# A change to a kernel

A Trainium2 kernel in raw Bass. Each change is traced through the code before it is run; then its result is given, and at the end why.

## The inputs

From the reference program:

~~~python
kernel_name = 'mk_lm_tower_d1_tok_ids1024_r4_de65ca'
~~~

The reference program's inputs, by name, type and shape:

~~~text
x: int32 [128, 128]
L0_tok_weight: float32 [32000, 256]
L0_attn_W_qkv: float32 [256, 768]
L0_attn_qn_w: float32 [256]
L0_attn_kn_w: float32 [256]
L0_attn_W_out: float32 [256, 256]
L0_attn_b_out: float32 [256]
L0_ffn_w_gate: int32 [768, 256]
L0_ffn_w_up: int32 [768, 256]
L0_ffn_w_down: int32 [256, 768]
~~~

## The kernel

This version passes the check below. Parts that the changes do not touch are left out, as marked.

~~~python
from contextlib import ExitStack
import concourse.bass as bass
from concourse import mybir
ALU = mybir.AluOpType
ACT = mybir.ActivationFunctionType
F32 = mybir.dt.float32
F16 = mybir.dt.float16
BF16 = mybir.dt.bfloat16
I32 = mybir.dt.int32
U32 = mybir.dt.uint32
AX_X = mybir.AxisListType.X
P = 128
TILES = 2
BLOCK = 32
HEAD = 16
W_SCALE = 32.0
MAX_VAL = 448.0
MIN_POW = 2.0 ** -6
TO_ULP = 1.5 * 2.0 ** 20
EXPONENT = 0x7F800000
INT8 = 127.0
EPS_LN = 1e-5
EPS_RMS = 1e-6
EPS_DEN = 1e-6
class Group:
    def __init__(self, pair, offset):
        self.pair, self.offset = pair, offset
    def plus(self, n):
        return Group(self.pair, self.offset + n)
    @property
    def slot(self):
        return self.offset % 2
    @property
    def first(self):
        return isinstance(self.pair, int) and self.offset == 0
    def past(self, n):
        return not isinstance(self.pair, int) or self.offset >= n
    def count(self, per, done=0):
        return self.pair * (2 * per) + (self.offset * per + done)
    def slot_count(self, per, done=0):
        return self.pair * per + (self.offset // 2 * per + done)
def lm_tower(nc, tokens, table, w_qkv, qn_w, kn_w, norm_cols, w_out, b_out, w_gate, w_up, w_down, out):
    N, B = tokens.shape
    VOCAB, D = table.shape
    HID = w_gate.shape[1]
    NG = B // TILES
    C = D // P
    J = HID // P
    NB = TILES * D // BLOCK
    HC = P // HEAD
    TOK = TILES * P
    HB = 3
    KVW = P + HC
    assert J % HB == 0 and N == P and D == 256 and TILES == 2 and B % TILES == 0 and HID % P == 0
    ctx = ExitStack()
    with ctx:
        def sb(name, shape, dt):
            return ctx.enter_context(nc.sbuf_tensor(name, shape, dt))
        def ps(name, shape):
            return ctx.enter_context(nc.psum_tensor(name, shape, F32))
        def sem(name):
            return ctx.enter_context(nc.semaphore(name))
# ... lines 63 to 81 left out
        ones_col = sb("ones_col", [P, 1], F32)
# ... lines 83 to 104 left out
        xn = sb("xn", [P, TILES * D], F32)
        x_parts = sb("x_parts", [P, 2, C, TILES, P], F16)
# ... lines 107 to 113 left out
        q_sq = sb("q_sq", [P, C, TOK], F32)
        q_sum = sb("q_sum", [P, TOK], F32)
        q_var = sb("q_var", [P, TILES], F32)
        q_eps = sb("q_eps", [P, TILES], F32)
        kv = sb("kv", [P, TILES, C, KVW], F32)
        den = sb("den", [P, TILES, C, HC], F32)
        rec = sb("rec", [P, TILES, C, HC], F32)
        on = sb("on", [P, TILES, D], F32)
        o_parts = sb("o_parts", [P, 2, C, TILES, P], F16)
# ... lines 123 to 128 left out
        yn = sb("yn", [P, TILES * D], F32)
        y_parts = sb("y_parts", [P, 2, C, TILES, P], F16)
# ... lines 131 to 137 left out
        ps_q = ps("ps_q", [P, 2 * D])
        ps_p = ps("ps_p", [P, 2 * D])
# ... lines 140 to 143 left out
        ps_o = [ps_s, ps_k[1]]
# ... lines 145 to 150 left out
        SET_POOL = 8
# ... lines 152 to 179 left out
        xh_done = sem("xh_done")
        xl_done = sem("xl_done")
# ... lines 182 to 188 left out
        qr_done = sem("qr_done")
        qsq_done = sem("qsq_done")
        qsum_done = sem("qsum_done")
        qss_done = sem("qss_done")
        qvar_done = sem("qvar_done")
        qeps_done = sem("qeps_done")
        kvps_done = sem("kvps_done")
        kv_done = sem("kv_done")
        o_done = sem("o_done")
        den_done = sem("den_done")
        rec_done = sem("rec_done")
        on_done = sem("on_done")
        ot_landed = sem("ot_landed")
        oh_done = sem("oh_done")
        ol_done = sem("ol_done")
        proj_done = sem("proj_done")
        h1_done = sem("h1_done")
# ... lines 206 to 209 left out
        yn_done = sem("yn_done")
        yt_landed = sem("yt_landed")
        yh_done = sem("yh_done")
        yl_done = sem("yl_done")
# ... lines 214 to 218 left out
        down_done = sem("down_done")
        res_done = sem("res_done")
        stored = [sem(f"stored_{s}") for s in range(2)]
        out_v = out.rearrange("(g t p) d -> g p t d", t=TILES, p=P)
        def parts(ap):
            v = ap.rearrange("p (n c t) e -> p n c (t e)", n=2, c=C)
            return v[:, 0], v[:, 1]
        def by_chunk(ap):
            return ap.rearrange("p (t c e) -> p c t e", t=TILES, c=C)
        blocks = lambda ap: ap.rearrange("p (b e) -> p b e", e=BLOCK)
        def spread(ap):
            return ap.unsqueeze(2).to_broadcast([P, NB, BLOCK])
        FIRST_LOOP, LAST_LOOP = 3, NG - 5
        PAIRS = (LAST_LOOP - FIRST_LOOP + 1) // 2
        def run(eng, step):
            for g in range(-4, FIRST_LOOP):
                step(Group(0, g), True, g + 3 >= 0, g + 2 >= 0, g + 1 >= 0, g >= 0, g >= 1)
            with eng.Fori(0, PAIRS) as pair:
                for o in range(2):
                    step(Group(pair, FIRST_LOOP + o), True, True, True, True, True, True)
            for g in range(FIRST_LOOP + 2 * PAIRS, NG + 1):
                step(Group(0, g), g + 4 < NG, g + 3 < NG, g + 2 < NG, g + 1 < NG, g < NG, True)
        block = ctx.enter_context(nc.Block())
        @block.sync
        def _(sp):
            sp.dma_start(idx_all[:, :], tokens).then_inc(idx_landed, 16)
            sp.dma_start(norm_row[:, 0, :], qn_w.partition_broadcast(P)).then_inc(small_landed, 16)
            sp.dma_start(norm_row[:, 1, :], kn_w.partition_broadcast(P)).then_inc(small_landed, 16)
            sp.dma_start(norm_col[:, :, :], norm_cols).then_inc(small_landed, 16)
            sp.dma_start(bias_row[:, :], b_out.partition_broadcast(P)).then_inc(small_landed, 16)
            sp.dma_start(wqkv_f[:, :, :], w_qkv.rearrange("(c p) n -> p c n", p=P)).then_inc(wqkv_landed, 16)
            for t in range(TILES):
                sp.wait_ge(rows_landed[0][t], 16)
            sp.dma_start(wout_f[:, :, :], w_out.rearrange("(c p) n -> p c n", p=P)).then_inc(wout_landed, 16)
            sp.dma_start(gate_i[:, :, :], w_gate.rearrange("(c p) n -> p c n", p=P)).then_inc(ffn_landed, 16)
            sp.dma_start(up_i[:, :, :], w_up.rearrange("(c p) n -> p c n", p=P)).then_inc(ffn_landed, 16)
            sp.dma_start(down_i[:, :, :], w_down.rearrange("(j p) n -> p j n", p=P)).then_inc(ffn_landed, 16)
            def transpose(dst, src, landed):
                sp.sem_inc(transposing, 1)
                sp.dma_start_transpose(dst[:, :, :], src[:, :, :, :, :].rearrange("p n c t e -> p (n c t e)")
                                       ).then_inc(landed, 16)
            def step(g, load, quant, norm, attn, ffn, tail):
                q, a, f, b = g.plus(2), g.plus(1), g, g.plus(-1)
                if ffn:
                    sp.wait_ge(yl_done, f.count(1, 1))
                    transpose(y_t, y_parts, yt_landed)
                if norm:
                    sp.wait_ge(xl_done, q.count(1, 1))
                    transpose(x_t, x_parts, xt_landed)
                if attn:
                    sp.wait_ge(ol_done, a.count(1, 1))
                    transpose(o_t, o_parts, ot_landed)
                if tail:
                    sp.wait_ge(res_done, b.count(1, 1))
                    row = b.count(1)
                    src = result[:, b.slot, :].rearrange("p (t d) -> p t d", t=TILES)
                    if isinstance(row, int):
                        dst = out_v[row]
                    else:
                        dst = out_v[bass.ds(row, 1)].rearrange("g p t d -> (g p) t d")
                    sp.dma_start(dst, src).then_inc(stored[b.slot], 16)
            run(sp, step)
            for s in range(2):
                sp.wait_ge(stored[s], 16 * (NG // 2))
        @block.gpsimd
        def _(pool):
            pool.memset(heads[:, :, :], 1.0).then_inc(set_pool, 1)
            pool.memset(ones_col[:, :], 1.0).then_inc(set_pool, 1)
            pool.memset(minus_half[:, :], -0.5).then_inc(set_pool, 1)
            pool.memset(plus_half[:, :], 0.5).then_inc(set_pool, 1)
            pool.memset(eps_ln[:, :], EPS_LN).then_inc(set_pool, 1)
            pool.memset(eps_k[:, :], EPS_RMS * W_SCALE ** 2).then_inc(set_pool, 1)
            pool.wait_ge(set_pool, 6)
            pool.affine_select(out=heads[:, :, :], in_=heads[:, :, :], compare_op=ALU.is_ge, fill=0.0,
                               base=0, pattern=[[-HEAD, HC], [0, HEAD]], channel_multiplier=1).then_inc(set_pool, 1)
            pool.wait_ge(set_pool, 7)
            pool.affine_select(out=heads[:, :, :], in_=heads[:, :, :], compare_op=ALU.is_ge, fill=0.0,
                               base=HEAD - 1, pattern=[[HEAD, HC], [0, HEAD]], channel_multiplier=-1).then_inc(set_pool, 1)
            pool.wait_ge(idx_landed, 16)
            def step(g, load, quant, norm, attn, ffn, tail):
                m, n, q, a, f, b = g.plus(4), g.plus(3), g.plus(2), g.plus(1), g, g.plus(-1)
                def low_part(fg, j):
                    pool.wait_ge(hh_done, fg.count(J, j + 1))
                    pool.tensor_tensor(hid_l[:, j, :], hid[:, j % HB, :], hid_h[:, j, :],
                                       ALU.subtract).then_inc(hl_done, 1)
                def gather(t):
                    pool.indirect_dma_start(
                        raw[:, m.slot, t * D:(t + 1) * D], None, table,
                        bass.IndirectOffsetOnAxis(ap=idx_now[:, m.slot, t:t + 1].bitcast(U32), axis=0),
                    ).then_inc(rows_landed[m.slot][t], 16)
                if norm:
                    pool.wait_ge(grid_done, q.count(1, 1))
                    if q.past(2):
                        pool.wait_ge(h1_done, q.count(1, -1))
                    pool.tensor_tensor(blocks(h0[:, q.slot, :]), blocks(grid[:, :]), spread(scale[:, :]),
                                       ALU.mult).then_inc(h0_done, 1)
                if load:
                    cols = m.count(TILES)
# ... lines 317 to 320 left out
                    for t in range(TILES):
                        if m.past(2):
                            pool.wait_ge(rows_landed[m.slot][t], m.slot_count(16))
                    pool.tensor_copy(idx_now[:, m.slot, :], src).then_inc(idx_staged, 1)
                if ffn:
                    pool.wait_ge(mv2_done, f.count(TILES, TILES))
# ... lines 327 to 372 left out
                if quant:
                    pool.wait_ge(magic_done, n.count(1, 1))
                    pool.tensor_tensor(shifted[:, :], xs[:, :], magic[:, :], ALU.add).then_inc(shifted_done, 1)
                if ffn:
                    low_part(f, 2)
                    low_part(f, 3)
                if quant:
                    pool.wait_ge(shifted_done, n.count(1, 1))
                    if n.past(1):
                        pool.wait_ge(h0_done, n.count(1))
                    pool.tensor_tensor(grid[:, :], shifted[:, :], magic[:, :], ALU.subtract).then_inc(grid_done, 1)
                if ffn:
                    low_part(f, 4)
            run(pool, step)
        @block.scalar
        def _(act):
            for c in range(C):
                act.wait_ge(wqkv_scaled, 2 * c + 2)
                act.activation(wqkv_h[:, c, :], wqkv_f[:, c, :], ACT.Copy).then_inc(wqkv_high, 1)
            act.wait_ge(wout_landed, 16)
            act.activation(wout_h[:, :, :], wout_f[:, :, :], ACT.Copy, scale=W_SCALE).then_inc(wout_high, 1)
            def step(g, load, quant, norm, attn, ffn, tail):
                q, a, f, b = g.plus(2), g.plus(1), g, g.plus(-1)
                def k_square(t):
                    act.wait_ge(kvp_done, a.count(TILES, t + 1))
                    act.activation(sq_junk[:, t, :], ps_k[t][:, 0:D], ACT.Square, scale=D ** -0.5,
                                   accum_out=k_ssq[:, t:t + 1]).then_inc(ssq_done, 1)
                def k_relu_tile(t):
                    if a.past(1):
                        act.wait_ge(kvps_done, a.count(TILES, t + 1 - TILES))
                    act.activation(k_relu[:, t, :], ps_k[t][:, 0:D], ACT.Relu).then_inc(kr_done, 1)
                def v_tile(t):
                    act.wait_ge(beta_done, a.count(1, 1))
                    act.activation(v_aug[:, t, :, 0:P], ps_k[t][:, D:2 * D].rearrange("p (c e) -> p c e", c=C),
                                   ACT.Copy, scale=v_aug[:, t, 0, P:P + 1]).then_inc(v_done, 1)
                def hidden(j):
                    act.wait_ge(gu_done, f.count(J, j + 1))
                    if f.past(1) or j >= 2:
                        act.wait_ge(hid_done, f.count(J, j + 1 - 2))
                    act.activation(sg[:, j % 2, :], ps_g[j % 2][:, 0, :], ACT.Silu,
                                   scale=1.0 / INT8).then_inc(sg_done, 1)
                def high_part(fg, j):
                    act.wait_ge(hid_done, fg.count(J, j + 1))
                    if fg.past(1):
                        act.wait_ge(down_done, fg.count(J, j + 1 - J))
                    act.activation(hid_h[:, j, :], hid[:, j % HB, :], ACT.Copy).then_inc(hh_done, 1)
                if attn:
                    k_square(0)
                if tail:
                    high_part(b, 5)
                if attn:
                    k_relu_tile(0)
                    k_square(1)
                    k_relu_tile(1)
                if ffn:
                    act.wait_ge(yn_done, f.count(TILES, TILES))
                    if f.past(1):
                        act.wait_ge(yt_landed, f.count(16))
                        act.wait_ge(gu_done, f.count(J))
                    act.activation(y_parts[:, 0], by_chunk(yn[:, :]), ACT.Copy).then_inc(yh_done, 1)
                if attn:
                    act.wait_ge(q_done, a.count(1, 1))
                    if a.past(1):
                        act.wait_ge(o_done, a.count(TILES))
                    act.activation(q_relu[:, :, :], ps_q[:, :].rearrange("p (c n) -> p c n", c=C),
                                   ACT.Relu).then_inc(qr_done, 1)
                    v_tile(0)
                    v_tile(1)
                    if a.past(1):
                        act.wait_ge(qsum_done, a.count(1))
                    act.activation(q_sq[:, :, :], ps_q[:, :].rearrange("p (c n) -> p c n", c=C),
                                   ACT.Square).then_inc(qsq_done, 1)
                    if a.first:
                        act.wait_ge(ffn_landed, 48)
                        act.activation(gate_w[:, :, :], gate_i[:, :, :], ACT.Copy).then_inc(ffn_w_ready, 1)
                        act.activation(up_w[:, :, :], up_i[:, :, :], ACT.Copy).then_inc(ffn_w_ready, 1)
                        act.activation(down_w[:, :, :], down_i[:, :, :], ACT.Copy).then_inc(ffn_w_ready, 1)
                if norm:
                    act.wait_ge(xn_done, q.count(TILES, TILES))
                    if q.past(1):
                        act.wait_ge(xt_landed, q.count(16))
                        act.wait_ge(q_done, q.count(1))
                    act.activation(x_parts[:, 0], by_chunk(xn[:, :]), ACT.Copy).then_inc(xh_done, 1)
                if ffn:
                    hidden(0)
                if attn:
                    act.wait_ge(on_done, a.count(TILES, TILES))
                    if a.past(1):
                        act.wait_ge(ot_landed, a.count(16))
                        act.wait_ge(proj_done, a.count(1))
                    act.activation(o_parts[:, 0], by_chunk(on[:, :, :].rearrange("p t d -> p (t d)")),
                                   ACT.Copy).then_inc(oh_done, 1)
                if ffn:
                    high_part(f, 0)
                    hidden(1)
                    high_part(f, 1)
                    hidden(2)
                    hidden(3)
                    high_part(f, 2)
                    hidden(4)
                    high_part(f, 3)
# ... lines 474 to 477 left out
        def _(dve):
            done = [0]
            def chain(ins):
                done[0] += 1
                ins.then_inc(set_dve, 1)
                dve.wait_ge(set_dve, done[0])
# ... lines 484 to 489 left out
            def scale_wqkv(c):
                dve.wait_ge(wqkv_landed, 16)
                dve.tensor_tensor(wqkv_f[:, c, 0:2 * D], wqkv_f[:, c, 0:2 * D],
                                  sign_row[:, :, :].rearrange("p a d -> p (a d)"), ALU.mult).then_inc(wqkv_scaled, 1)
                dve.tensor_scalar(wqkv_f[:, c, 2 * D:3 * D], wqkv_f[:, c, 2 * D:3 * D], W_SCALE, None,
                                  ALU.mult).then_inc(wqkv_scaled, 1)
            def low_weights():
                for c in range(C):
                    dve.wait_ge(wqkv_high, c + 1)
                    dve.tensor_tensor(wqkv_l[:, c, :], wqkv_f[:, c, :], wqkv_h[:, c, :],
                                      ALU.subtract).then_inc(wqkv_low, 1)
                dve.wait_ge(wout_high, 1)
                dve.scalar_tensor_tensor(wout_l[:, :, :], wout_f[:, :, :], W_SCALE, wout_h[:, :, :],
                                         ALU.mult, ALU.subtract).then_inc(wout_low, 1)
            def masks():
                dve.wait_ge(set_pool, SET_POOL)
                for c in range(C):
                    dve.tensor_scalar(kv_mask[:, c, :], heads[:, :, :].rearrange("p h e -> p (h e)"),
                                      norm_abs[:, c:c + 1], None, ALU.mult).then_inc(masks_ready, 1)
                    dve.tensor_scalar(sum_mask[:, c, :], heads[:, :, 0], norm_abs[:, c:c + 1], None,
                                      ALU.mult).then_inc(masks_ready, 1)
            def step(g, load, quant, norm, attn, ffn, tail):
                n, q, a, f, b = g.plus(3), g.plus(2), g.plus(1), g, g.plus(-1)
                def hidden(fg, j):
                    dve.wait_ge(sg_done, fg.count(J, j + 1))
                    if fg.past(1) or j >= HB:
                        dve.wait_ge(hl_done, fg.count(J, j + 1 - HB))
                    dve.scalar_tensor_tensor(hid[:, j % HB, :], ps_g[j % 2][:, 1, :], 0.5 / INT8, sg[:, j % 2, :],
                                             ALU.mult, ALU.mult).then_inc(hid_done, 1)
                def kv_out(t):
                    if a.first and t == 0:
                        dve.wait_ge(masks_ready, 2 * C)
                    dve.wait_ge(kvps_done, a.count(TILES, t + 1))
                    if a.past(1):
                        dve.wait_ge(o_done, a.count(TILES, t + 1 - TILES))
                    src = ps_kv[t][:, 0:C * (P + 1)].rearrange("p (c e) -> p c e", c=C)
                    dve.tensor_tensor(kv[:, t, :, 0:P], src[:, :, 0:P], kv_mask[:, :, :], ALU.mult).then_inc(kv_done, 1)
                    dve.tensor_tensor(kv[:, t, :, P:KVW], src[:, :, P:P + 1].to_broadcast([P, C, HC]),
                                      sum_mask[:, :, :], ALU.mult).then_inc(kv_done, 1)
                def normalise():
                    dve.wait_ge(qeps_done, a.count(1, 1))
                    for t in range(TILES):
                        dve.wait_ge(o_done, a.count(TILES, t + 1))
                        src = ps_o[t][:, 0:C * KVW].rearrange("p (c e) -> p c e", c=C)
                        dve.tensor_scalar(den[:, t, :, :], src[:, :, P:KVW], q_eps[:, t:t + 1], None,
                                          ALU.add).then_inc(den_done, 1)
                    for t in range(TILES):
                        dve.wait_ge(den_done, a.count(TILES, t + 1))
                        dve.reciprocal(rec[:, t, :, :], den[:, t, :, :]).then_inc(rec_done, 1)
                    if a.past(1):
                        dve.wait_ge(ol_done, a.count(1))
                    for t in range(TILES):
                        dve.wait_ge(rec_done, a.count(TILES, t + 1))
                        src = ps_o[t][:, 0:C * KVW].rearrange("p (c e) -> p c e", c=C)
                        dve.tensor_tensor(on[:, t, :].rearrange("p (c h e) -> p c h e", c=C, h=HC),
                                          src[:, :, 0:P].rearrange("p c (h e) -> p c h e", h=HC),
                                          rec[:, t, :, :].unsqueeze(3).to_broadcast([P, C, HC, HEAD]),
                                          ALU.mult).then_inc(on_done, 1)
                if ffn:
                    dve.wait_ge(proj_done, f.count(1, 1))
                    dve.wait_ge(bias_done, f.count(1, 1))
                    dve.scalar_tensor_tensor(h1[:, f.slot, :], ps_p[:, :], W_SCALE ** -2, h0[:, f.slot, :],
                                             ALU.mult, ALU.add).then_inc(h1_done, 1)
                    dve.wait_ge(h1_done, f.count(1, 1))
                    for t in range(TILES):
                        dve.bn_stats(stats2[:, t, :], h1[:, f.slot, t * D:(t + 1) * D]).then_inc(stats2_done, 1)
                    if f.past(1):
# ... lines 557 to 567 left out
                    dve.wait_ge(stats1_done, q.count(TILES, TILES))
                    dve.sem_inc(seen, 1)
                    for t in range(TILES):
                        dve.bn_aggr(mv1[:, t, :], stats1[:, t, :]).then_inc(mv1_done, 1)
                    if q.first:
                        masks()
                if ffn:
                    dve.wait_ge(rstd2_done, f.count(1, 1))
                    if f.past(1):
                        dve.wait_ge(yh_done, f.count(1))
                        dve.wait_ge(yl_done, f.count(1))
                    for t in range(TILES):
                        dve.tensor_scalar(yn[:, t * D:(t + 1) * D], h1[:, f.slot, t * D:(t + 1) * D],
                                          mv2[:, t, 0:1], rstd2[:, t:t + 1], ALU.subtract,
                                          ALU.mult).then_inc(yn_done, 1)
                    dve.wait_ge(yh_done, f.count(1, 1))
                    dve.tensor_tensor(y_parts[:, 1], by_chunk(yn[:, :]), y_parts[:, 0], ALU.subtract).then_inc(yl_done, 1)
                if norm:
                    dve.wait_ge(rstd1_done, q.count(1, 1))
                    if q.past(1):
                        dve.wait_ge(xh_done, q.count(1))
                        dve.wait_ge(xl_done, q.count(1))
                    for t in range(TILES):
                        dve.tensor_scalar(xn[:, t * D:(t + 1) * D], h0[:, q.slot, t * D:(t + 1) * D],
                                          mv1[:, t, 0:1], rstd1[:, t:t + 1], ALU.subtract,
                                          ALU.mult).then_inc(xn_done, 1)
                if attn:
                    kv_out(0)
                    kv_out(1)
                    dve.wait_ge(qsq_done, a.count(1, 1))
                    if a.past(1):
                        dve.wait_ge(qss_done, a.count(1))
                    dve.tensor_tensor(q_sum[:, :], q_sq[:, 0, :], q_sq[:, 1, :], ALU.add).then_inc(qsum_done, 1)
                if norm:
                    dve.wait_ge(xh_done, q.count(1, 1))
                    dve.tensor_tensor(x_parts[:, 1], by_chunk(xn[:, :]), x_parts[:, 0], ALU.subtract).then_inc(xl_done, 1)
                if attn:
                    dve.wait_ge(qss_done, a.count(1, 1))
                    dve.tensor_scalar(q_var[:, :], ps_q[:, 0:TILES], EPS_DEN ** 2 / D,
                                      EPS_DEN ** 2 * EPS_RMS * W_SCALE ** 2, ALU.mult, ALU.add).then_inc(qvar_done, 1)
                if quant:
                    for t in range(TILES):
                        dve.wait_ge(rows_landed[n.slot][t], n.slot_count(16, 16))
                    dve.tensor_reduce(amax[:, :], blocks(raw[:, n.slot, :]), AX_X, ALU.max,
                                      apply_absolute_value=True).then_inc(amax_done, 1)
                if attn:
                    normalise()
                if ffn:
                    hidden(f, 0)
                if quant:
                    dve.wait_ge(amax_done, n.count(1, 1))
                    if n.past(1):
                        dve.wait_ge(h0_done, n.count(1))
                    dve.tensor_scalar(scale[:, :], amax[:, :], 1.0 / MAX_VAL, 2.0 ** -126, ALU.mult,
                                      ALU.max).then_inc(scale_done, 1)
                    dve.wait_ge(scale_done, n.count(1, 1))
                    if n.past(1):
                        dve.wait_ge(xs_done, n.count(1))
                    dve.reciprocal(inv_scale[:, :], scale[:, :]).then_inc(inv_done, 1)
                    if n.first:
                        scale_wqkv(0)
                if attn:
                    dve.wait_ge(oh_done, a.count(1, 1))
                    dve.tensor_tensor(o_parts[:, 1], by_chunk(on[:, :, :].rearrange("p t d -> p (t d)")),
                                      o_parts[:, 0], ALU.subtract).then_inc(ol_done, 1)
                if ffn:
                    hidden(f, 1)
                if quant:
                    dve.wait_ge(xs_done, n.count(1, 1))
                    dve.tensor_scalar(pow2[:, :].bitcast(I32), xs[:, :].bitcast(I32), EXPONENT, None,
                                      ALU.bitwise_and).then_inc(pow2_done, 1)
                    dve.wait_ge(pow2_done, n.count(1, 1))
                    if n.past(1):
                        dve.wait_ge(grid_done, n.count(1))
                    dve.tensor_scalar(magic[:, :], pow2[:, :], MIN_POW, TO_ULP, ALU.max, ALU.mult).then_inc(magic_done, 1)
                    if n.first:
                        scale_wqkv(1)
# ... lines 645 to 647 left out
                if tail:
# ... lines 649 to 651 left out
                    dve.scalar_tensor_tensor(result[:, b.slot, :], ps_d[:, :, :].rearrange("p t d -> p (t d)"),
                                             2.0 / INT8, h1[:, b.slot, :], ALU.mult, ALU.add).then_inc(res_done, 1)
                if ffn:
                    hidden(f, 3)
                if attn:
                    dve.wait_ge(xn_done, a.count(TILES, TILES))
                    rows = h0[:, a.slot, :].rearrange("p (t d) -> p t d", t=TILES)
                    dve.tensor_tensor(rows, rows, bias_row[:, :].unsqueeze(1).to_broadcast([P, TILES, D]),
                                      ALU.add).then_inc(bias_done, 1)
                if ffn:
                    hidden(f, 4)
            run(dve, step)
        @block.tensor
        def _(pe):
            pe.wait_ge(set_pool, SET_POOL)
            def high_products(dst, x, w_h, w_l):
                for c in range(C):
                    pe.matmul(dst, *order(x, w_h, c), start=(c == 0), stop=False)
                    pe.matmul(dst, *order(x, w_l, c), start=False, stop=False)
            def low_products(dst, x, w_h):
                for c in range(C):
                    last = pe.matmul(dst, *order(x, w_h, c), start=False, stop=(c == C - 1))
                return last
            def order(x, w, c):
                return (w(c), x(c)) if x(c).shape[1] == TOK else (x(c), w(c))
            def step(g, load, quant, norm, attn, ffn, tail):
                a, f, b = g.plus(1), g, g.plus(-1)
                def project_kv(t):
                    if t == 0:
                        if a.past(1):
                            pe.wait_ge(kv_done, a.count(2 * TILES))
                    else:
                        if a.past(1):
                            pe.wait_ge(on_done, a.count(TILES))
                    xt = [lambda c, s=s: s[:, c, t * P:(t + 1) * P] for s in parts(x_t[:, :, :])]
                    w = [lambda c, s=s: s[:, c, D:3 * D] for s in (wqkv_h, wqkv_l)]
                    if t == 0:
                        if a.first:
                            pe.wait_ge(wqkv_low, C)
                        pe.wait_ge(xt_landed, a.count(16, 16))
                    high_products(ps_k[t][:, :], xt[0], w[0], w[1])
                    low_products(ps_k[t][:, :], xt[1], w[0]).then_inc(kvp_done, 1)
                def down(fg, j):
                    pe.wait_ge(hl_done, fg.count(J, j + 1))
                    if j == 0:
                        if fg.past(1):
                            pe.wait_ge(res_done, fg.count(1))
                    for t in range(TILES):
                        for n, part in enumerate((hid_h, hid_l)):
                            last = pe.matmul(ps_d[:, t, :], part[:, j, t * P:(t + 1) * P], down_w[:, j, :],
                                             start=(j == 0 and t == 0 and n == 0),
                                             stop=(j == J - 1 and t == TILES - 1 and n == 1), skip_group_check=True)
                    last.then_inc(down_done, 1)
                def gate_up(j):
                    if f.past(1) or j >= 2:
                        pe.wait_ge(hid_done, f.count(J, j + 1 - 2))
                    if f.first and j == 0:
                        pe.wait_ge(ffn_w_ready, 3)
                    if j == 0:
                        pe.wait_ge(yt_landed, f.count(16, 16))
                    for n, part in enumerate(parts(y_t[:, :, :])):
                        for m, w in enumerate((gate_w, up_w)):
                            for c in range(C):
                                last = pe.matmul(ps_g[j % 2][:, m, :], w[:, c, j * P:(j + 1) * P], part[:, c, :],
                                                 start=(n == 0 and m == 0 and c == 0),
                                                 stop=(n == 1 and m == 1 and c == C - 1), skip_group_check=True)
                    last.then_inc(gu_done, 1)
                def kv_product(t):
                    pe.wait_ge(v_done, a.count(TILES, t + 1))
                    for c in range(C):
                        last = pe.matmul(ps_kv[t][:, c * (P + 1):(c + 1) * (P + 1)],
                                         k_relu[:, t, c * P:(c + 1) * P], v_aug[:, t, c, :], start=True, stop=True)
                    last.then_inc(kvps_done, 1)
                def attend(t):
                    pe.wait_ge(kv_done, a.count(2 * TILES, 2 * t + 2))
                    if t == 0:
                        pe.wait_ge(qr_done, a.count(1, 1))
                    for c in range(C):
                        last = pe.matmul(ps_o[t][:, c * KVW:(c + 1) * KVW], q_relu[:, c, t * P:(t + 1) * P],
                                         kv[:, t, c, :], start=True, stop=True)
                    last.then_inc(o_done, 1)
                if attn:
                    project_kv(0)
                    project_kv(1)
                    if a.past(1):
                        pe.wait_ge(qvar_done, a.count(1))
                    for m in range(C):
                        w = [lambda c, s=s: s[:, c, m * P:(m + 1) * P] for s in (wqkv_h, wqkv_l)]
                        xt = [lambda c, s=s: s[:, c, :] for s in parts(x_t[:, :, :])]
                        high_products(ps_q[:, m * TOK:(m + 1) * TOK], xt[0], w[0], w[1])
                        last = low_products(ps_q[:, m * TOK:(m + 1) * TOK], xt[1], w[0])
                    last.then_inc(q_done, 1)
                if tail:
                    down(b, 1)
                    down(b, 2)
                if attn:
                    if a.past(1):
                        pe.wait_ge(on_done, a.count(TILES, 1 - TILES))
                    kv_product(0)
                    kv_product(1)
                if tail:
                    down(b, 3)
                if attn:
                    attend(0)
                    pe.wait_ge(qsum_done, a.count(1, 1))
                    for t in range(TILES):
                        last = pe.matmul(ps_q[:, t:t + 1], q_sum[:, t * P:(t + 1) * P], ones_col[:, :],
                                         start=True, stop=True)
                    last.then_inc(qss_done, 1)
                    attend(1)
                if ffn:
                    gate_up(0)
                    gate_up(1)
                if tail:
                    down(b, 4)
                if ffn:
                    gate_up(2)
                if tail:
                    down(b, 5)
                if ffn:
                    gate_up(3)
                    down(f, 0)
                    gate_up(4)
                if attn:
                    pe.wait_ge(ot_landed, a.count(16, 16))
                    if a.past(1):
                        pe.wait_ge(h1_done, a.count(1))
                    if a.first:
                        pe.wait_ge(wout_low, 1)
                    w = [lambda c, s=s: s[:, c, :] for s in (wout_h, wout_l)]
                    for t in range(TILES):
                        ot = [lambda c, s=s: s[:, c, t * P:(t + 1) * P] for s in parts(o_t[:, :, :])]
                        high_products(ps_p[:, t * D:(t + 1) * D], ot[0], w[0], w[1])
                        last = low_products(ps_p[:, t * D:(t + 1) * D], ot[1], w[0])
                    last.then_inc(proj_done, 1)
                if ffn:
                    gate_up(5)
            run(pe, step)
def kernel(**inputs):
# ... lines 791 to 810 left out
    for name, a in laid_out.items():
        a = np.ascontiguousarray(a)
        arrays[name] = a
        args.append(nc.dram_tensor(name, a.shape, mb.dt.from_np(a.dtype), kind="ExternalInput").ap())
    n, b = laid_out["tokens"].shape
    d = laid_out["table"].shape[1]
    args.append(nc.dram_tensor("out", (b * n, d), mb.dt.float32, kind="ExternalOutput").ap())
# ... lines 818 to 821 left out
~~~

## The check

Each version is built for the chip and then run in the instruction-level simulator with its race detector on. The run must end, and the outputs must be finite and agree with the reference within bounds. A version can fail by a data race, a semaphore race, a deadlock, NaN or inf, wrong values, a read of memory that it has not written, or a refusal by the build. The simulator fills memory that was never written with NaN and refuses most reads of bytes that still belong to an earlier tile.

## Change 1, to the kernel above

~~~diff
--- before.py
+++ after.py
@@ -225,6 +225,8 @@
             return v[:, 0], v[:, 1]
         def by_chunk(ap):
             return ap.rearrange("p (t c e) -> p c t e", t=TILES, c=C)
+        def chunks(ap):
+            return ap.rearrange("p (c e) -> p c e", c=C)
         blocks = lambda ap: ap.rearrange("p (b e) -> p b e", e=BLOCK)
         def spread(ap):
             return ap.unsqueeze(2).to_broadcast([P, NB, BLOCK])
@@ -260,13 +262,13 @@
             def step(g, load, quant, norm, attn, ffn, tail):
                 q, a, f, b = g.plus(2), g.plus(1), g, g.plus(-1)
                 if ffn:
-                    sp.wait_ge(yl_done, f.count(1, 1))
+                    sp.wait_ge(yl_done, f.count(TILES, TILES))
                     transpose(y_t, y_parts, yt_landed)
                 if norm:
                     sp.wait_ge(xl_done, q.count(1, 1))
                     transpose(x_t, x_parts, xt_landed)
                 if attn:
-                    sp.wait_ge(ol_done, a.count(1, 1))
+                    sp.wait_ge(ol_done, a.count(TILES, TILES))
                     transpose(o_t, o_parts, ot_landed)
                 if tail:
                     sp.wait_ge(res_done, b.count(1, 1))
@@ -425,23 +427,24 @@
                     k_square(1)
                     k_relu_tile(1)
                 if ffn:
-                    act.wait_ge(yn_done, f.count(TILES, TILES))
                     if f.past(1):
                         act.wait_ge(yt_landed, f.count(16))
                         act.wait_ge(gu_done, f.count(J))
-                    act.activation(y_parts[:, 0], by_chunk(yn[:, :]), ACT.Copy).then_inc(yh_done, 1)
+                    for t in range(TILES):
+                        act.wait_ge(yn_done, f.count(TILES, t + 1))
+                        act.activation(y_parts[:, 0, :, t, :], chunks(yn[:, t * D:(t + 1) * D]), ACT.Copy).then_inc(yh_done, 1)
                 if attn:
                     act.wait_ge(q_done, a.count(1, 1))
+                    if a.past(1):
+                        act.wait_ge(qsum_done, a.count(1))
+                    act.activation(q_sq[:, :, :], ps_q[:, :].rearrange("p (c n) -> p c n", c=C),
+                                   ACT.Square).then_inc(qsq_done, 1)
+                    v_tile(0)
+                    v_tile(1)
                     if a.past(1):
                         act.wait_ge(o_done, a.count(TILES))
                     act.activation(q_relu[:, :, :], ps_q[:, :].rearrange("p (c n) -> p c n", c=C),
                                    ACT.Relu).then_inc(qr_done, 1)
-                    v_tile(0)
-                    v_tile(1)
-                    if a.past(1):
-                        act.wait_ge(qsum_done, a.count(1))
-                    act.activation(q_sq[:, :, :], ps_q[:, :].rearrange("p (c n) -> p c n", c=C),
-                                   ACT.Square).then_inc(qsq_done, 1)
                     if a.first:
                         act.wait_ge(ffn_landed, 48)
                         act.activation(gate_w[:, :, :], gate_i[:, :, :], ACT.Copy).then_inc(ffn_w_ready, 1)
@@ -456,12 +459,12 @@
                 if ffn:
                     hidden(0)
                 if attn:
-                    act.wait_ge(on_done, a.count(TILES, TILES))
                     if a.past(1):
                         act.wait_ge(ot_landed, a.count(16))
                         act.wait_ge(proj_done, a.count(1))
-                    act.activation(o_parts[:, 0], by_chunk(on[:, :, :].rearrange("p t d -> p (t d)")),
-                                   ACT.Copy).then_inc(oh_done, 1)
+                    for t in range(TILES):
+                        act.wait_ge(on_done, a.count(TILES, t + 1))
+                        act.activation(o_parts[:, 0, :, t, :], chunks(on[:, t, :]), ACT.Copy).then_inc(oh_done, 1)
                 if ffn:
                     high_part(f, 0)
                     hidden(1)
@@ -526,25 +529,27 @@
                     dve.tensor_tensor(kv[:, t, :, 0:P], src[:, :, 0:P], kv_mask[:, :, :], ALU.mult).then_inc(kv_done, 1)
                     dve.tensor_tensor(kv[:, t, :, P:KVW], src[:, :, P:P + 1].to_broadcast([P, C, HC]),
                                       sum_mask[:, :, :], ALU.mult).then_inc(kv_done, 1)
-                def normalise():
-                    dve.wait_ge(qeps_done, a.count(1, 1))
-                    for t in range(TILES):
-                        dve.wait_ge(o_done, a.count(TILES, t + 1))
-                        src = ps_o[t][:, 0:C * KVW].rearrange("p (c e) -> p c e", c=C)
-                        dve.tensor_scalar(den[:, t, :, :], src[:, :, P:KVW], q_eps[:, t:t + 1], None,
-                                          ALU.add).then_inc(den_done, 1)
-                    for t in range(TILES):
-                        dve.wait_ge(den_done, a.count(TILES, t + 1))
-                        dve.reciprocal(rec[:, t, :, :], den[:, t, :, :]).then_inc(rec_done, 1)
-                    if a.past(1):
-                        dve.wait_ge(ol_done, a.count(1))
-                    for t in range(TILES):
-                        dve.wait_ge(rec_done, a.count(TILES, t + 1))
-                        src = ps_o[t][:, 0:C * KVW].rearrange("p (c e) -> p c e", c=C)
-                        dve.tensor_tensor(on[:, t, :].rearrange("p (c h e) -> p c h e", c=C, h=HC),
-                                          src[:, :, 0:P].rearrange("p c (h e) -> p c h e", h=HC),
-                                          rec[:, t, :, :].unsqueeze(3).to_broadcast([P, C, HC, HEAD]),
-                                          ALU.mult).then_inc(on_done, 1)
+                def normaliser(t):
+                    dve.wait_ge(o_done, a.count(TILES, t + 1))
+                    src = ps_o[t][:, 0:C * KVW].rearrange("p (c e) -> p c e", c=C)
+                    dve.tensor_scalar(den[:, t, :, :], src[:, :, P:KVW], q_eps[:, t:t + 1], None,
+                                      ALU.add).then_inc(den_done, 1)
+                def inverse(t):
+                    dve.wait_ge(den_done, a.count(TILES, t + 1))
+                    dve.reciprocal(rec[:, t, :, :], den[:, t, :, :]).then_inc(rec_done, 1)
+                def normalise(t):
+                    if a.past(1):
+                        dve.wait_ge(ol_done, a.count(TILES, t + 1 - TILES))
+                    dve.wait_ge(rec_done, a.count(TILES, t + 1))
+                    src = ps_o[t][:, 0:C * KVW].rearrange("p (c e) -> p c e", c=C)
+                    dve.tensor_tensor(on[:, t, :].rearrange("p (c h e) -> p c h e", c=C, h=HC),
+                                      src[:, :, 0:P].rearrange("p c (h e) -> p c h e", h=HC),
+                                      rec[:, t, :, :].unsqueeze(3).to_broadcast([P, C, HC, HEAD]),
+                                      ALU.mult).then_inc(on_done, 1)
+                def attention_low(t):
+                    dve.wait_ge(oh_done, a.count(TILES, t + 1))
+                    dve.tensor_tensor(o_parts[:, 1, :, t, :], chunks(on[:, t, :]), o_parts[:, 0, :, t, :],
+                                      ALU.subtract).then_inc(ol_done, 1)
                 if ffn:
                     dve.wait_ge(proj_done, f.count(1, 1))
                     dve.wait_ge(bias_done, f.count(1, 1))
@@ -574,14 +579,15 @@
                 if ffn:
                     dve.wait_ge(rstd2_done, f.count(1, 1))
                     if f.past(1):
-                        dve.wait_ge(yh_done, f.count(1))
-                        dve.wait_ge(yl_done, f.count(1))
+                        dve.wait_ge(yl_done, f.count(TILES))
                     for t in range(TILES):
                         dve.tensor_scalar(yn[:, t * D:(t + 1) * D], h1[:, f.slot, t * D:(t + 1) * D],
                                           mv2[:, t, 0:1], rstd2[:, t:t + 1], ALU.subtract,
                                           ALU.mult).then_inc(yn_done, 1)
-                    dve.wait_ge(yh_done, f.count(1, 1))
-                    dve.tensor_tensor(y_parts[:, 1], by_chunk(yn[:, :]), y_parts[:, 0], ALU.subtract).then_inc(yl_done, 1)
+                    for t in range(TILES):
+                        dve.wait_ge(yh_done, f.count(TILES, t + 1))
+                        dve.tensor_tensor(y_parts[:, 1, :, t, :], chunks(yn[:, t * D:(t + 1) * D]),
+                                          y_parts[:, 0, :, t, :], ALU.subtract).then_inc(yl_done, 1)
                 if norm:
                     dve.wait_ge(rstd1_done, q.count(1, 1))
                     if q.past(1):
@@ -591,35 +597,25 @@
                         dve.tensor_scalar(xn[:, t * D:(t + 1) * D], h0[:, q.slot, t * D:(t + 1) * D],
                                           mv1[:, t, 0:1], rstd1[:, t:t + 1], ALU.subtract,
                                           ALU.mult).then_inc(xn_done, 1)
-                if attn:
-                    kv_out(0)
-                    kv_out(1)
-                    dve.wait_ge(qsq_done, a.count(1, 1))
-                    if a.past(1):
-                        dve.wait_ge(qss_done, a.count(1))
-                    dve.tensor_tensor(q_sum[:, :], q_sq[:, 0, :], q_sq[:, 1, :], ALU.add).then_inc(qsum_done, 1)
-                if norm:
-                    dve.wait_ge(xh_done, q.count(1, 1))
-                    dve.tensor_tensor(x_parts[:, 1], by_chunk(xn[:, :]), x_parts[:, 0], ALU.subtract).then_inc(xl_done, 1)
-                if attn:
-                    dve.wait_ge(qss_done, a.count(1, 1))
-                    dve.tensor_scalar(q_var[:, :], ps_q[:, 0:TILES], EPS_DEN ** 2 / D,
-                                      EPS_DEN ** 2 * EPS_RMS * W_SCALE ** 2, ALU.mult, ALU.add).then_inc(qvar_done, 1)
                 if quant:
                     for t in range(TILES):
                         dve.wait_ge(rows_landed[n.slot][t], n.slot_count(16, 16))
                     dve.tensor_reduce(amax[:, :], blocks(raw[:, n.slot, :]), AX_X, ALU.max,
                                       apply_absolute_value=True).then_inc(amax_done, 1)
                 if attn:
-                    normalise()
-                if ffn:
-                    hidden(f, 0)
+                    dve.wait_ge(qsq_done, a.count(1, 1))
+                    if a.past(1):
+                        dve.wait_ge(qss_done, a.count(1))
+                    dve.tensor_tensor(q_sum[:, :], q_sq[:, 0, :], q_sq[:, 1, :], ALU.add).then_inc(qsum_done, 1)
                 if quant:
                     dve.wait_ge(amax_done, n.count(1, 1))
                     if n.past(1):
                         dve.wait_ge(h0_done, n.count(1))
                     dve.tensor_scalar(scale[:, :], amax[:, :], 1.0 / MAX_VAL, 2.0 ** -126, ALU.mult,
                                       ALU.max).then_inc(scale_done, 1)
+                if attn:
+                    kv_out(0)
+                if quant:
                     dve.wait_ge(scale_done, n.count(1, 1))
                     if n.past(1):
                         dve.wait_ge(xs_done, n.count(1))
@@ -627,9 +623,26 @@
                     if n.first:
                         scale_wqkv(0)
                 if attn:
-                    dve.wait_ge(oh_done, a.count(1, 1))
-                    dve.tensor_tensor(o_parts[:, 1], by_chunk(on[:, :, :].rearrange("p t d -> p (t d)")),
-                                      o_parts[:, 0], ALU.subtract).then_inc(ol_done, 1)
+                    kv_out(1)
+                if attn:
+                    dve.wait_ge(qss_done, a.count(1, 1))
+                    dve.tensor_scalar(q_var[:, :], ps_q[:, 0:TILES], EPS_DEN ** 2 / D,
+                                      EPS_DEN ** 2 * EPS_RMS * W_SCALE ** 2, ALU.mult, ALU.add).then_inc(qvar_done, 1)
+                    dve.wait_ge(qeps_done, a.count(1, 1))
+                    normaliser(0)
+                    inverse(0)
+                    normaliser(1)
+                    normalise(0)
+                    inverse(1)
+                    normalise(1)
+                    attention_low(0)
+                if ffn:
+                    hidden(f, 0)
+                if attn:
+                    attention_low(1)
+                if norm:
+                    dve.wait_ge(xh_done, q.count(1, 1))
+                    dve.tensor_tensor(x_parts[:, 1], by_chunk(xn[:, :]), x_parts[:, 0], ALU.subtract).then_inc(xl_done, 1)
                 if ffn:
                     hidden(f, 1)
                 if quant:
@@ -749,18 +762,19 @@
                         pe.wait_ge(on_done, a.count(TILES, 1 - TILES))
                     kv_product(0)
                     kv_product(1)
-                if tail:
-                    down(b, 3)
-                if attn:
-                    attend(0)
+                if attn:
                     pe.wait_ge(qsum_done, a.count(1, 1))
                     for t in range(TILES):
                         last = pe.matmul(ps_q[:, t:t + 1], q_sum[:, t * P:(t + 1) * P], ones_col[:, :],
                                          start=True, stop=True)
                     last.then_inc(qss_done, 1)
+                    attend(0)
                     attend(1)
                 if ffn:
                     gate_up(0)
+                if tail:
+                    down(b, 3)
+                if ffn:
                     gate_up(1)
                 if tail:
                     down(b, 4)
~~~

### Trace

1. The diff, in order.
 - `chunks(ap)`: a view helper, `[P, D]` to `[P, C, P]`.
 - SP: the waits on `yl_done` and `ol_done` become two per group.
 - ACT, y: `y_parts[:, 0]` is written per tile, with two `yh_done` increments.
 - ACT, q: `q_sq` moves ahead of `v_tile(0)` and `v_tile(1)`. `q_relu` moves behind them. Both read `ps_q`.
 - ACT, o: `o_parts[:, 0]` is written per tile, with two `oh_done` increments.
 - DVE: `normalise` is split into `normaliser`, `inverse` and `normalise`, over `den`, `rec` and `on`, and the low part in `o_parts` becomes `attention_low`.
 - DVE, y: the `yh_done` reuse wait is dropped, and the low part is per tile.
 - DVE order: amax, `q_sum`, scale, `kv_out(0)`, reciprocal, `kv_out(1)`, `q_var`, attention, the x low part.
 - PE: the `ones_col` matmuls into `ps_q` go ahead of `attend(0)`, and `down(b, 3)` goes behind `gate_up(0)`.

2. Shapes. D=256 and C=2. `yn[:, t*D:(t+1)*D]` is `[P,256]`, and `chunks` gives `[P,2,128]`. `y_parts[:, 0, :, t, :]` is `[P,2,128]` with chunk stride TILES*P. `by_chunk` had element (t,c,e) going to (c,t,e), so each tile lands on the same bytes. `on[:, t, :]` behaves likewise. All operands are SBUF with dim 0 as partition, on ACT and DVE, so they are legal.

3. Counts for `yl_done` and `ol_done`. For f=0 SP waits for `count(2,2)`=2, for f=1 it waits for 4, and for f=NG-1 it waits for 2NG. Inside the loop, for pair p and offset 3, `count(2,2)` is 4p+8, which is 2(2p+3)+2. DVE adds two per group, so these match. `oh_done` and `yh_done` are waited on at 2g+1 and 2g+2, again two increments each. The printed lines hold no old-style wait on these four. The omitted ones cannot be checked.

4. Does dropping `yh_done` at the reuse of `yn` expose ACT's read? DVE waits for `yl_done >= 2f`. Each low part waited for the `yh_done` of its own tile, so ACT's read of `yn` was complete. For `on`, `ol_done >= 2a+t-1` covers the previous group's tile t and, through it, its `oh_done`. The writes into `y_parts[:, 1]` follow a `yh_done` that ACT reached only after `yt_landed`, which counts 16 per transpose. That also covers the previous transpose's read, and the same holds for `o_parts`.

5. DVE's attention chain. `normaliser(0)` takes den_done to 2a+1, and `inverse(0)` waits for 2a+1. `normaliser(1)` takes it to 2a+2. `normalise(0)` waits for rec_done 2a+1, and `inverse(1)` waits for den_done 2a+2. `normalise(1)` waits for rec_done 2a+2. Each read after a write on the same engine has its semaphore. Reuse of `rec` follows an `oh_done` wait, which implies `on_done`.

6. Is there a cycle? At g=-1 (a=0), PE projects, then needs `v_done`, which ACT gives after `q_done` and `q_sq`, with `beta_done` coming from lines left out. PE then needs `qsum_done`. DVE produces it after amax, with no `kvps_done` wait ahead of it. `kv_out` needs `kvps_done`, which PE has already given. `attend` needs `kv_done` and `qr_done`. ACT reaches `q_relu` after `v_tile(1)`, with only the previous group's `o_done` to meet. No cycle shows.
 At a middle trip, `attention_low(0)` needs `oh_done`, behind ACT's `hidden(0)`, which needs `gate_up(0)`. PE issues that after `attend(1)` and it depends on `yt_landed`, already fed by `yl_done`. SP waits for `xl_done(q)` before `ol_done(a)`. DVE now makes ol first and then xl, and xl needs only `xh_done`, so SP is delayed but not blocked. `down(b, 3)` stays between down 2 and down 4, so `down_done` numbering holds. `high_part(f, 3)` needs `down_done` 6f-2, which that down gives.

7. Who reads `ps_q` before the `ones_col` matmuls overwrite columns 0 and 1? The readers of the projection are `q_sq` and `q_relu`, both on ACT over all 512 columns. Before the change PE ran `attend(0)`, with `pe.wait_ge(qr_done, a.count(1, 1))`, and only then waited for `qsum_done` and issued the matmuls. So `qr_done` covered the relu's read and `qsum_done`, through `qsq_done`, covered the square's. Now the matmuls come first.

8. Run that for a=0. PE completes the projection and q_done=1. ACT issues `q_sq` (qsq_done=1), `v_tile(0)` and `v_tile(1)` (v_done=2), then `q_relu`. DVE waits for `qsq_done >= 1`, writes `q_sum`, and qsum_done=1. PE passes `kv_product(0)` at v_done 1 and `kv_product(1)` at v_done 2, then `qsum_done >= 1`, and issues `pe.matmul(ps_q[:, t:t + 1], ...)`. What does v_done=2 say about `q_relu`? Nothing: it fires on completion of `v_tile(1)`, which stands in front of the relu on ACT. DVE's waits ahead of `q_sum` are on `rows_landed`, `xh`/`xl` history and `qsq_done`, none on `qr_done`. The first `qr_done` wait on PE is inside `attend(0)`, behind the write.

9. Does a later group close it? For a=1 ACT adds `act.wait_ge(o_done, a.count(TILES))`, that is 2, given by the previous group's `attend(1)`. That can only delay the relu. The last group has the same shape. `attend(0)` still waits for `qr_done`, so `q_relu` itself reaches its consumer, but the read of `ps_q` stays open against the write.

10. Consequence. `ps_q` is `[P, 512]` F32, 2 KiB, one bank. The Trainium skill's PSUM page states that TensorE writing a bank and quadrant while ScalarE reads it is a collision, whichever addresses. Here the bytes overlap as well: columns 0 and 1 hold token values that the relu needs. If the matmul wins, `q_relu` takes sums of squares for two tokens, so wrong values would follow too, dependent on timing.

11. Other `ps_q` users. `q_var` waits for `qss_done`, and the next projection waits for `qvar_done`. The previous relu is covered by `attend(0)`'s `qr_done`. `q_sum` reuse waits for the previous `qss_done`, and `q_sq` reuse waits for `qsum_done`. All of these are ordered.

12. Forecast. The one fault found is the unordered pair of `q_relu` reading `ps_q` on ACT and the `ones_col` matmuls writing it on PE. It is present from the first group with no path of semaphores between them, on every schedule. The race detector should report it before any comparison of values.

Verdict before the run: it fails with a data race (chance of passing: 3 in 100).

### Result

The version failed with a data race.

~~~text
PsumBankConflict: PSUM bank conflict (core 0): PE WRITE(ps_q) and the earlier Activation READ(ps_q) both use PSUM bank 2, partitions 0-31, and nothing orders them: the earlier instruction is Activation instruction #12 and engine PE is only synchronized with Activation instructions through #11.
Prior Instruction I-836 : ACT Activation out=[dt.float32@q_relu_set:[[512, 128], [1, 512]]] in=[dt.float32@ps_q_set:[[512, 128], [1, 512]], 0, 1, 0] func=ActivationFunctionType.Relu  update:S[qr_done]++1
Current Instruction I-2726 :  PE Matmult wait:S[qsum_done]>=1 out=[dt.float32@ps_q_set:[[512, 128], [1, 1]]] in=[dt.float32@ones_col_set:[[1, 128], [1, 1]], dt.float32@q_sum_set:[[256, 128], [1, 128]]] start_tensor_calc=True stop_tensor_calc=True tile_size=(128, 128) tile_position=(0, 0) 
~~~

## Trying a fix

Steps 7 to 10 found this fault. Activation #12 is the first `q_relu`; #11, where PE's knowledge ends, is `v_tile(1)`. I-2726, released by `qsum_done` at 1, is the `ones_col` matmul. It needs a `qr_done` wait in front, since `attend(0)` now waits behind it.

~~~diff
--- before.py
+++ after.py
@@ -764,4 +764,5 @@
                     kv_product(1)
                 if attn:
+                    pe.wait_ge(qr_done, a.count(1, 1))
                     pe.wait_ge(qsum_done, a.count(1, 1))
                     for t in range(TILES):
~~~

`qr_done` at a+1 means that this group's relu has read `ps_q`; `qsum_done` covers the square. `q_var`, behind `qss_done`, is then ordered after the relu too. The relu needs only the previous group's `o_done` beyond the V tiles, so the new wait closes no cycle in the printed lines. No count changes, and the wait in `attend(0)` becomes redundant. The remaining risk is a second fault in the reordered DVE work against Pool lines left out. Chance of passing: 88 in 100.

The patched version passed the check.

The patched version passed: in the simulator `qr_done` orders the relu's read of `ps_q` before the `ones_col` matmuls, and the changed counts raised nothing further. It was not run on a chip. The patch cures the fault and gives up only issuing those sums before the relu ends; they stay ahead of `attend(0)`.

## Why change 1 failed

The rule is in the Trainium skill's PSUM page: TensorE writing a bank and quadrant while ScalarE reads it is a collision, so a semaphore must order the pair. Before the change, `attend(0)` came first, and its `qr_done` wait covered the relu's read. `qsum_done` covered it as well, because `q_sq` stood behind the relu on ACT. The change took away both: it moved `q_sq` ahead of the relu and the matmuls ahead of `attend(0)`. It also moved the relu behind the V tiles, so that the `v_done` waits in `kv_product`, which had covered the relu too, no longer do.

A chip would be exposed too: the page gives an error and mostly wrong read data for a collision. How the two fall in time on a chip is not run.

The trace in hindsight. The forecast was right. Steps 7 and 8 decided it: `qr_done` had covered the relu, and `v_done` 2 ends just in front of it.

Step 11 is false where it says that all the other `ps_q` users are ordered. In the failing version `q_var` on DVE reads `ps_q` after `qss_done`, which no longer implies `qr_done`, so nothing orders that read against the relu's read on ACT. The PSUM page counts two engines reading one bank and quadrant at once as a collision too. The message does not name that pair. The patched version orders it as well, since `qss_done` again follows `qr_done`.

Step 8's list of the DVE waits ahead of `q_sum` is not complete: the printed lines also wait there for `stats1_done` and `rstd1_done`. The message shows that no path through them carries the relu to PE.

The counts recomputed agree: 4p+8 in step 3, 2a+t-1 in step 4, 6f-2 in step 6 and 2 in step 9. Step 6 left `beta_done` to lines not printed. The patched version keeps the per-tile counts and the DVE and ACT order, so its pass supports steps 3 to 6 in the simulator. The wrong values of step 10 were not seen, since the check stopped at the bank conflict.

To carry over. When producers on one engine are reordered and a consumer's PSUM write is moved ahead of another block, list every access by another engine to that bank and quadrant, and find for each one the wait, before the write, that covers it. A wait inside the block that was passed over no longer counts.
